# PSUM placement of the hidden-activation transpose in the FFN stage, and the per-slot order of TensorE and ScalarE work around it

A Trainium2 kernel in raw Bass, reviewed for correctness before it was run.

## The reference

~~~python
import numpy as np
import jax
import jax.numpy as jnp
def _softmax(x, axis=-1):
    return jax.nn.softmax(x, axis=axis)
def _gelu(x):
    return jax.nn.gelu(x, approximate=True)
def _silu(x):
    return jax.nn.silu(x)
def _sigmoid(x):
    return jax.nn.sigmoid(x)
def _layernorm(x, axis=-1, eps=1e-05):
    m = jnp.mean(x, axis=axis, keepdims=True)
    v = jnp.var(x, axis=axis, keepdims=True)
    return (x - m) / jnp.sqrt(v + eps)
def _scatter_add(tgt, idx, src, axis=0):
    return tgt.at[idx].add(src)
def _segment_sum(src, seg, n):
    return jax.ops.segment_sum(src, seg, n)
kernel_name = 'mk_xattn_ffn_d1_seqx_r8_e0f634'
def setup_inputs(seed: int=0):
    np.random.seed(seed)
    _w = jnp.asarray
    def _rec_inputs():
        import jax
        import jax.numpy as jnp
        _rk = jax.random.key(seed)
        x = -0.0002928 + 1 * jax.random.normal(jax.random.fold_in(_rk, 1), (128, 64, 128), jnp.float32)
        _lenS = 64 - jax.random.randint(jax.random.fold_in(_rk, 7), (128,), 0, max(1, 64 // 4) + 1, jnp.int32)
        _lenS2 = 64 - jax.random.randint(jax.random.fold_in(_rk, 8), (128,), 0, max(1, 64 // 4) + 1, jnp.int32)
        _ctx_1024P = jax.random.normal(jax.random.fold_in(_rk, 11), (128, 16, 128), jnp.float32)
        _ctx_1024c = jax.random.dirichlet(jax.random.fold_in(_rk, 511), 0.3 * jnp.ones((16,), jnp.float32), (128, 64))
        _ctx_1024t = jnp.einsum('bsk,bkd->bsd', _ctx_1024c, _ctx_1024P)
        _ctx_1024t = _ctx_1024t * jax.lax.rsqrt(jnp.mean(jnp.square(_ctx_1024t)) + 1e-12) * 0.953939
        ctx_1024 = -1.39393e-06 + 0.999914 * (_ctx_1024t + 0.3 * jax.random.normal(jax.random.fold_in(_rk, 611), (128, 64, 128), jnp.float32))
        _validS = jnp.arange(64)[None, :] < _lenS[:, None]
        _validS2 = jnp.arange(64)[None, :] < _lenS2[:, None]
        _causal = jnp.tril(jnp.ones((64, 64), dtype=bool))
        mask_BxS2_bf0 = jnp.logical_not(jnp.ones((128, 64), dtype=bool))
        return (x, ctx_1024, mask_BxS2_bf0)
    x, ctx_1024, mask_BxS2_bf0 = _rec_inputs()
    def _L0_xattn_setup():
        import jax, jax.numpy as jnp
        import numpy as np
        DIM = 128
        HEADS = 16
        DIM_HEAD = 64
        INNER = HEADS * DIM_HEAD
        B, N = (2, 256)
        SCALE = DIM_HEAD ** (-0.5)
        key = jax.random.key(seed)
        ks = jax.random.split(key, 9)
        s_in = 1.0 / np.sqrt(DIM)
        s_inner = 1.0 / np.sqrt(INNER)
        return {'q': jax.random.normal(ks[0], (B, N, DIM), jnp.float32), 'k': jax.random.normal(ks[1], (B, N, DIM), jnp.float32), 'v': jax.random.normal(ks[2], (B, N, DIM), jnp.float32), 'Wq': jax.random.normal(ks[3], (DIM, INNER), jnp.float32) * s_in, 'Wk': jax.random.normal(ks[4], (DIM, INNER), jnp.float32) * s_in, 'Wv': jax.random.normal(ks[5], (DIM, INNER), jnp.float32) * s_in, 'Wo': jax.random.normal(ks[6], (INNER, DIM), jnp.float32) * s_inner, 'bo': jax.random.normal(ks[7], (DIM,), jnp.float32) * s_inner, 'mask': jnp.zeros((B, N), dtype=bool)}
    _L0_xattn_all = _L0_xattn_setup()
    _L0_xattn_in = {k: v for k, v in _L0_xattn_all.items() if k in ('Wq', 'Wk', 'Wv', 'Wo', 'bo')}
    del _L0_xattn_all
    def _L0_ffn_setup():
        import jax, jax.numpy as jnp
        import numpy as np
        HIDDEN = 128
        INNER = 512
        def _weight_quant(w):
            scale = 1.0 / jnp.clip(jnp.mean(jnp.abs(w)), 1e-05)
            wq = jnp.clip(jnp.round(w * scale), -1.0, 1.0) / scale
            return w + jax.lax.stop_gradient(wq - w)
        def _act_quant(x):
            scale = 127.0 / jnp.clip(jnp.max(jnp.abs(x), axis=-1, keepdims=True), 1e-05)
            xq = jnp.clip(jnp.round(x * scale), -128.0, 127.0) / scale
            return x + jax.lax.stop_gradient(xq - x)
        def _bitlinear(x, w):
            return jnp.einsum('bsi,oi->bso', _act_quant(x), _weight_quant(w))
        key = jax.random.key(seed)
        k0, k1, k2, k3 = jax.random.split(key, 4)
        x = jax.random.normal(k0, (4, 256, HIDDEN), dtype=jnp.float32)
        w_gate = jax.random.normal(k1, (INNER, HIDDEN), dtype=jnp.float32) / np.sqrt(HIDDEN)
        w_up = jax.random.normal(k2, (INNER, HIDDEN), dtype=jnp.float32) / np.sqrt(HIDDEN)
        w_down = jax.random.normal(k3, (HIDDEN, INNER), dtype=jnp.float32) / np.sqrt(INNER)
        return {'x': x, 'w_gate': w_gate, 'w_up': w_up, 'w_down': w_down}
    _L0_ffn_all = _L0_ffn_setup()
    _L0_ffn_in = {k: v for k, v in _L0_ffn_all.items() if k in ('w_gate', 'w_up', 'w_down')}
    del _L0_ffn_all
    return {'x': x, 'ctx_1024': ctx_1024, 'mask_BxS2_bf0': mask_BxS2_bf0, 'L0_xattn_Wq': _L0_xattn_in['Wq'], 'L0_xattn_Wk': _L0_xattn_in['Wk'], 'L0_xattn_Wv': _L0_xattn_in['Wv'], 'L0_xattn_Wo': _L0_xattn_in['Wo'], 'L0_xattn_bo': _L0_xattn_in['bo'], 'L0_ffn_w_gate': _L0_ffn_in['w_gate'], 'L0_ffn_w_up': _L0_ffn_in['w_up'], 'L0_ffn_w_down': _L0_ffn_in['w_down']}
def reference(x, ctx_1024, mask_BxS2_bf0, L0_xattn_Wq, L0_xattn_Wk, L0_xattn_Wv, L0_xattn_Wo, L0_xattn_bo, L0_ffn_w_gate, L0_ffn_w_up, L0_ffn_w_down):
    import jax
    import jax.numpy as jnp
    def _L0_xattn_ref(q, k, v, Wq, Wk, Wv, Wo, bo, mask):
        import jax, jax.numpy as jnp
        import numpy as np
        DIM = 128
        HEADS = 16
        DIM_HEAD = 64
        INNER = HEADS * DIM_HEAD
        B, N = (2, 256)
        SCALE = DIM_HEAD ** (-0.5)
        b, n, _ = q.shape
        h, d = (HEADS, DIM_HEAD)
        def split_heads(x):
            return x.reshape(b, n, h, d).transpose(0, 2, 1, 3)
        qh = split_heads(q @ Wq)
        kh = split_heads(k @ Wk)
        vh = split_heads(v @ Wv)
        dots = jnp.einsum('bhid,bhjd->bhij', qh, kh) * SCALE
        mask_value = -jnp.finfo(dots.dtype).max
        dots = jnp.where(mask[:, None, None, :], mask_value, dots)
        causal = jnp.triu(jnp.ones((n, n), dtype=bool), k=1)
        dots = jnp.where(causal[None, None, :, :], mask_value, dots)
        attn = jax.nn.softmax(dots, axis=-1)
        out = jnp.einsum('bhij,bhjd->bhid', attn, vh)
        out = out.transpose(0, 2, 1, 3).reshape(b, n, h * d)
        return out @ Wo + bo
    def _L0_ffn_ref(x, w_gate, w_up, w_down):
        import jax, jax.numpy as jnp
        import numpy as np
        HIDDEN = 128
        INNER = 512
        def _weight_quant(w):
            scale = 1.0 / jnp.clip(jnp.mean(jnp.abs(w)), 1e-05)
            wq = jnp.clip(jnp.round(w * scale), -1.0, 1.0) / scale
            return w + jax.lax.stop_gradient(wq - w)
        def _act_quant(x):
            scale = 127.0 / jnp.clip(jnp.max(jnp.abs(x), axis=-1, keepdims=True), 1e-05)
            xq = jnp.clip(jnp.round(x * scale), -128.0, 127.0) / scale
            return x + jax.lax.stop_gradient(xq - x)
        def _bitlinear(x, w):
            return jnp.einsum('bsi,oi->bso', _act_quant(x), _weight_quant(w))
        gate = jax.nn.silu(_bitlinear(x, w_gate))
        up = _bitlinear(x, w_up)
        return _bitlinear(gate * up, w_down)
    x = x + _L0_xattn_ref(_layernorm(x, axis=-1), ctx_1024, ctx_1024, L0_xattn_Wq, L0_xattn_Wk, L0_xattn_Wv, L0_xattn_Wo, L0_xattn_bo, mask_BxS2_bf0)
    x = x + _L0_ffn_ref(_layernorm(x, axis=-1), L0_ffn_w_gate, L0_ffn_w_up, L0_ffn_w_down)
    return x
_drawn_inputs = setup_inputs
def setup_inputs(seed=0):
    import zlib
    import numpy as np
    out = dict(_drawn_inputs(seed))
    spreads = {}
    factors = {}
    for name, (base, spread) in spreads.items():
        noise = np.random.default_rng([zlib.crc32(name.encode()), seed]).standard_normal(out[name].shape)
        drawn = base * np.exp(spread * noise) if base else spread * noise
        out[name] = jnp.asarray(drawn.astype(out[name].dtype))
    for name, factor in factors.items():
        out[name] = (out[name] * factor).astype(out[name].dtype)
    return out
~~~

## The kernel before

This version passed the check below.

Parts that the change does not touch are left out, as marked.

~~~python
import math
from contextlib import ExitStack
import numpy as np
import concourse.bass as bass
from concourse import mybir
F32 = mybir.dt.float32
F32R = mybir.dt.float32r
BF16 = mybir.dt.bfloat16
U8 = mybir.dt.uint8
ALU = mybir.AluOpType
ACT = mybir.ActivationFunctionType
AX = mybir.AxisListType.X
P = 128
FLT_MAX = float(np.finfo(np.float32).max)
ROUND = 1.5 * 2.0**23
EPS_LN = 1e-5
EPS_Q = 1e-5
QMAX = 127.0
def build(nc, x, ctx, mask, wq, wk, wv, wo, bo, w_gate, w_up, w_down, ident, causal, chooser, out):
    B, S, D = x.shape
    INNER = wq.shape[1]
    DH = 64
    H = INNER // DH
    HP = H // 2
    F = w_gate.shape[0]
    FB = F // P
    PAIRS = B * S // P
    GP = 4
    GROUPS = PAIRS // GP
    BODY = 2 * GP
    BODIES = PAIRS // BODY
    BANK = 512
    SCALE = DH ** -0.5
    assert D == P and 2 * S == P and H == 16 and PAIRS % BODY == 0 and F == BANK
    tok = lambda a: a.rearrange("b s d -> (b s) d").rearrange("(g q p) d -> g p q d", q=GP, p=P)
    x_g, ctx_g, out_g = tok(x), tok(ctx), tok(out)
    with ExitStack() as es:
        sb = lambda name, shape, dt=F32: es.enter_context(nc.sbuf_tensor(name, shape, dt))
        sem = lambda name: es.enter_context(nc.semaphore(name))
        ps = lambda name, n: es.enter_context(nc.psum_tensor(name, [P, n * BANK], F32))
        ps_s = ps("ps_s", 2)
        ps_kv = ps("ps_kv", 2)
        ps_a = ps("ps_a", 1)
        ps_b = ps("ps_b", 1)
        ps_h = ps_b[:, 0:F // 2].bitcast(BF16)
        ps_g = ps("ps_g", 1)
        ps_u = ps("ps_u", 1)
        ps_x = ps_u[:, 0:P]
        id_sb = sb("id_sb", [P, P])
        causal_sb = sb("causal_sb", [P, S])
        bo_sb = sb("bo_sb", [P, D])
        m_hi = sb("m_hi", [P, 2, HP, D], F32R)
        m_lo = sb("m_lo", [P, 2, HP, D], F32R)
        n_hi = sb("n_hi", [P, 2, HP, D], F32R)
        n_lo = sb("n_lo", [P, 2, HP, D], F32R)
        wg_t = sb("wg_t", [P, F], BF16)
        wu_t = sb("wu_t", [P, F], BF16)
        wd_t = sb("wd_t", [P, FB, D], BF16)
        ws = sb("ws", [P, 3])
        ws_rec = sb("ws_rec", [P, 3])
        ws_half = sb("ws_half", [P, 1])
        neg_half = sb("neg_half", [P, 1])
        neg_round = sb("neg_round", [P, 1])
        bias_sb = sb("bias_sb", [P, PAIRS, S])
        ctx_in = [sb(f"ctx_in{i}", [P, GP, D]) for i in range(2)]
        x_in = [sb(f"x_in{i}", [P, GP, D]) for i in range(2)]
        x_res = [sb(f"x_res{i}", [P, GP, D]) for i in range(2)]
        xn = [sb(f"xn{i}", [P, GP, D]) for i in range(2)]
        xn_t = [sb(f"xn_t{i}", [P, GP * P]) for i in range(2)]
        ct_hi = [sb(f"ct_hi{i}", [P, GP * P], F32R) for i in range(2)]
        ct_lo = [sb(f"ct_lo{i}", [P, GP * P], F32R) for i in range(2)]
        kp = [sb(f"kp{i}", [P, H, GP * P]) for i in range(2)]
        x1 = [sb(f"x1_{i}", [P, GP, D]) for i in range(2)]
        vp = [sb(f"vp{i}", [P, 2, HP, D]) for i in range(2)]
        prob = [sb(f"prob{i}", [P, H, S]) for i in range(2)]
        prob_t = sb("prob_t", [P, HP, P])
        row_max = [sb(f"row_max{i}", [P, H]) for i in range(2)]
        row_sum = sb("row_sum", [P, H])
        row_rec = [sb(f"row_rec{i}", [P, H]) for i in range(2)]
        st1, mv1, ve1, rs1 = sb("st1", [P, 6]), sb("mv1", [P, 2]), sb("ve1", [P, 1]), sb("rs1", [P, 1])
        st2, mv2, ve2, rs2 = sb("st2", [P, 6]), sb("mv2", [P, 2]), sb("ve2", [P, 1]), sb("rs2", [P, 1])
        xn2 = sb("xn2", [P, D])
        xq = sb("xq", [P, D])
        xq_t = sb("xq_t", [P, P], BF16)
        amax2, clip2, qs2 = sb("amax2", [P, 1]), sb("clip2", [P, 1]), sb("qs2", [P, 1])
        g_half = sb("g_half", [P, 4])
        h_scale = sb("h_scale", [P, 4])
        o_scale = sb("o_scale", [P, 4])
        tanh_sb = sb("tanh_sb", [P, F])
        gated = sb("gated", [P, F])
        hid = sb("hid", [P, F])
        hid_q = sb("hid_q", [P, F])
        hid_b = sb("hid_b", [P, F], BF16)
        id_bf = sb("id_bf", [P, P], BF16)
        hid_t = sb("hid_t", [P, FB, P], BF16)
        amax3, clip3, rec3, qs3 = (sb(n, [P, 1]) for n in ("amax3", "clip3", "rec3", "qs3"))
        scratch = kp[1][:, :, :].rearrange("p a b -> p (a b)")
        cut = lambda i, n=1024: scratch[:, i * 1024:i * 1024 + n]
        w_raw = [cut(0), cut(1), cut(2)]
        w_t = [cut(3 + i).rearrange("p (a d) -> p a d", d=D) for i in range(3)]
        wo_sb = cut(6).rearrange("p (a d) -> p a d", d=D)
        f_raw = vp[1][:, :, :, :].rearrange("p b a e -> p (b a e)")[:, 0:3 * F].rearrange("p (w f) -> p w f", w=3)
        tern = [hid, hid_q, gated]
        ones_sb = xn2
        f_sum = row_sum
        spare = kp[0][0:2, :, :].rearrange("p a b -> p (a b)")
        mask_bf = spare[:, 2048:4096].bitcast(BF16)
        mask_u8 = spare[:, 4096:5120].bitcast(U8)
        choose_f = sb("choose_f", [2, P])
        choose = sb("choose", [2, P], BF16)
        wqkv_in = [sem(f"w{n}_in") for n in "kqv"]
        wo_in, ffn_in, id_in, mask_in, small_in, bo_in = (sem(n) for n in (
            "wo_in", "ffn_in", "id_in", "mask_in", "small_in", "bo_in"))
        ctx_loaded = [sem(f"ctx_loaded{i}") for i in range(2)]
        x_loaded = [sem(f"x_loaded{i}") for i in range(2)]
        xres_loaded = [sem(f"xres_loaded{i}") for i in range(2)]
        stored = [sem(f"stored{i}") for i in range(2)]
        const_set, absum_done, mean_ready, mean_done, tern_step = (sem(n) for n in (
            "const_set", "absum_done", "mean_ready", "mean_done", "tern_step"))
        wt_ready, wt_evac, tern_t, tern_evac = (sem(n) for n in (
            "wt_ready", "wt_evac", "tern_t", "tern_evac"))
        m_ready, m_hi_done, m_lo_done, n_ready, n_hi_done, n_lo_done = (sem(n) for n in (
            "m_ready", "m_hi_done", "m_lo_done", "n_ready", "n_hi_done", "n_lo_done"))
        mask_step, maskrow_ready, bias_done = sem("mask_step"), sem("maskrow_ready"), sem("bias_done")
        ctxt_ready, xnt_ready, k_ready, v_ready, scores_ready = (sem(n) for n in (
            "ctxt_ready", "xnt_ready", "k_ready", "v_ready", "scores_ready"))
        pt_ready, attn_ready, xqt_ready, gate_ready, up_ready, ht_ready, down_ready = (sem(n) for n in (
            "pt_ready", "attn_ready", "xqt_ready", "gate_ready", "up_ready", "ht_ready", "down_ready"))
        ctxt_evac, xnt_evac, k_evac, v_evac, pt_evac, xqt_evac, ht_evac, exp_done, tanh_done = (sem(n) for n in (
            "ctxt_evac", "xnt_evac", "k_evac", "v_evac", "pt_evac", "xqt_evac", "ht_evac", "exp_done", "tanh_done"))
        ctlo_ready, biased, max_done, sum_step, ln1_step, xn_ready = (sem(n) for n in (
            "ctlo_ready", "biased", "max_done", "sum_step", "ln1_step", "xn_ready"))
        x1_done, ln2_step, xq_ready, h_step, hq_ready, hb_ready, x2_done = (sem(n) for n in (
            "x1_done", "ln2_step", "xq_ready", "h_step", "hq_ready", "hb_ready", "x2_done"))
        shifted, normed, rstd1_done, rstd2_done, xres_ready = (sem(n) for n in (
            "shifted", "normed", "rstd1_done", "rstd2_done", "xres_ready"))
        HEADS_BY_PARITY = [*range(0, H, 2), *range(1, H, 2)]
        LN1_STEPS, LN2_STEPS, H_STEPS = 3, 9, 7
        def live(it, c, back=0):
            return not isinstance(it, int) or 0 <= BODY * it + c - back < PAIRS
        def group_ahead(it, c, n):
            return not isinstance(it, int) or 2 * it + c // GP + n < GROUPS
        def first(it, c):
            return isinstance(it, int) and it == 0 and c == 0
        def v_bank(it, c, u):
            return (2, 0, 0, 2)[u] if group_ahead(it, c, 1) else (2, 0, 1, 3)[u]
        def slots(eng, slot, tail):
            for c in range(BODY):
# ... lines 149 to 156 left out
        def _(sp):
# ... lines 158 to 175 left out
            def group(it, par):
                g = 2 * it + par
                dyn = lambda v, k: v[g + k] if isinstance(it, int) else v[bass.ds(g + k, 1)].rearrange(
                    "o p q d -> (o p) q d")
                if group_ahead(it, par * GP, 2):
                    sp.wait_ge(xn_ready, GP * g + GP)
                    sp.dma_start(x_in[par][:], dyn(x_g, 2)).then_inc(x_loaded[par], 16)
                    sp.wait_ge(ctxt_ready, g + 1)
                    sp.dma_start(ctx_in[par][:], dyn(ctx_g, 2)).then_inc(ctx_loaded[par], 16)
                if group_ahead(it, par * GP, 1):
                    if not isinstance(it, int) or g:
                        sp.wait_ge(x1_done, GP * g)
                    sp.dma_start(x_res[1 - par][:], dyn(x_g, 1)).then_inc(xres_loaded[1 - par], 16)
                if not isinstance(it, int) or g:
                    sp.wait_ge(x2_done, GP * g)
                    sp.dma_start(dyn(out_g, -1), x1[1 - par][:]).then_inc(stored[1 - par], 16)
# ... lines 192 to 205 left out
        def _(pe):
            mm = nc.tensor.matmul
            banks = [ps_s[:, 0:BANK], ps_s[:, BANK:], ps_kv[:, 0:BANK], ps_kv[:, BANK:],
                     ps_a[:, :], ps_b[:, :], ps_g[:, :], ps_u[:, :]]
            pe.wait_ge(mask_step, 2)
            for k in range(8):
                mm(banks[k], choose[:], mask_bf[:, k * BANK:(k + 1) * BANK],
                   start=True, stop=True).then_inc(maskrow_ready, 1)
            def transpose_ctx(par, dst):
                for k in range(GP):
# ... lines 216 to 234 left out
            for par in range(2):
                r = slice(DH * par, DH * par + DH)
                for half in range(2):
                    for k in range(4):
                        a = 4 * half + k
                        t = mm(banks[2 * par + half][:, k * P:(k + 1) * P], w_t[0][r, a, :], w_t[1][r, a, :],
                               start=True, stop=True)
                    t.then_inc(m_ready, 1)
            def transpose_x(par):
# ... lines 244 to 246 left out
            def k_unit(h, par, dst):
                hi, lo = m_hi[:, h % 2, h // 2, :], m_lo[:, h % 2, h // 2, :]
                mm(dst, hi, ct_hi[par][:], start=True, stop=False)
                mm(dst, hi, ct_lo[par][:], start=False, stop=False)
                mm(dst, lo, ct_hi[par][:], start=False, stop=True).then_inc(k_ready, 1)
            pe.wait_ge(ctlo_ready, 1)
            pe.wait_ge(bias_done, 8)
            for n, h in enumerate(HEADS_BY_PARITY):
# ... lines 255 to 262 left out
                if n == 8:
                    pe.wait_ge(absum_done, 3)
                    pe.wait_ge(const_set, 4)
                    mm(ps_kv[:, 0:3], ones_sb[:], f_sum[:, 0:3], start=True, stop=True).then_inc(mean_ready, 1)
                if n == 12:
                    pe.wait_ge(ctx_loaded[1], 16)
                    transpose_ctx(1, ps_b)
                    pe.wait_ge(xn_ready, 2 * GP)
                    pe.wait_ge(xnt_evac, 1)
# ... lines 272 to 275 left out
            def rest_of_setup():
# ... lines 277 to 286 left out
                for par in range(2):
                    r = slice(DH * par, DH * par + DH)
                    for half in range(2):
                        if par == 1:
                            pe.wait_ge(ctlo_ready, 2)
                            pe.wait_ge(xnt_evac, 2)
                        for k in range(4):
                            a = 4 * half + k
                            t = mm(banks[(6, 4)[par] + half][:, k * P:(k + 1) * P], w_t[2][r, a, :], wo_sb[r, a, :],
                                   start=True, stop=True)
                        t.then_inc(n_ready, 1)
                pe.wait_ge(tern_evac, 2)
                transpose_ternary(2, banks[3])
            def slot(it, c):
                s = BODY * it + c
                g, q, par = 2 * it + c // GP, c % GP, c // GP % 2
                def v_quarter(u):
                    v_dst = banks[v_bank(it, c, u)]
                    if live(it, c):
                        if first(it, c):
                            pe.wait_ge(n_lo_done, u + 1)
                        if u == 0 and live(it, c, 1):
                            pe.wait_ge(v_evac, 8 * s)
                        elif u == 1:
                            pe.wait_ge(biased, s + 1)
                        elif u and group_ahead(it, c, 1):
                            pe.wait_ge(v_evac, 8 * s + (4, 2)[u == 3])
                        h2, half = u // 2, u % 2
                        hi, lo = (w[:, h2, 4 * half:4 * half + 4, :].rearrange("p a e -> p (a e)") for w in (n_hi, n_lo))
                        cols = slice(q * P, q * P + P)
                        mm(v_dst, ct_hi[par][:, cols], hi, start=True, stop=False)
                        mm(v_dst, ct_hi[par][:, cols], lo, start=False, stop=False)
                        mm(v_dst, ct_lo[par][:, cols], hi, start=False, stop=True).then_inc(v_ready, 1)
                def k_quarter(u):
                    k_dst = banks[3] if u in (0, 3) else banks[1]
                    if live(it, c) and group_ahead(it, c, 1):
                        if first(it, c) and u == 0:
                            pe.wait_ge(tern_evac, 3)
                        if u != 1:
                            pe.wait_ge(k_evac, 16 + 4 * s + (0, None, 2, 1)[u])
                        k_unit(4 * q + u, 1 - par, k_dst)
                if live(it, c):
                    if q == 0:
                        pe.wait_ge(k_evac, 16 * g + 16)
                        pe.wait_ge(xnt_evac, g + 1)
                    if first(it, c):
                        pe.wait_ge(mean_done, 1)
                    if live(it, c, 1):
                        pe.wait_ge(v_evac, 8 * s - 2)
                        if not isinstance(it, int) or group_ahead(it, c - 1, 1):
                            pe.wait_ge(k_evac, 16 + 4 * s - 1)
                    for half in range(2):
                        for b in range(2):
                            cols = slice(q * P + b * S, q * P + b * S + S)
                            t = mm(ps_s[b * S:(b + 1) * S, half * BANK:(half + 1) * BANK], xn_t[par][:, cols],
                                   kp[par][:, half * 8:half * 8 + 8, cols], start=True, stop=True)
                    t.then_inc(scores_ready, 1)
                if first(it, c):
                    rest_of_setup()
                early = q == 0 and group_ahead(it, c, 1)
                if early:
                    v_quarter(0)
                if live(it, c, 2):
                    if live(it, c, 3):
                        pe.wait_ge(h_step, H_STEPS * (s - 3) + 2)
                    pe.wait_ge(xq_ready, s - 1)
                    nc.tensor.transpose(ps_x, xq[:], id_sb[:]).then_inc(xqt_ready, 1)
                if live(it, c) and q == 0 and group_ahead(it, c, 1):
                    pe.wait_ge(ctlo_ready, g + 2)
                    pe.wait_ge(xnt_evac, g + 2)
                if live(it, c, 3):
                    pe.wait_ge(hb_ready, s - 2)
                    for k in range(FB):
                        t = nc.tensor.transpose(ps_h[:, k * P:(k + 1) * P], hid_b[:, k * P:(k + 1) * P], id_bf[:])
                    t.then_inc(ht_ready, 1)
                def prob_transposes(half, dst):
                    for k in range(4):
                        a = 4 * half + k
                        t = nc.tensor.transpose(
                            dst[:, k * P:(k + 1) * P],
                            prob[(c - 1) % 2][:, 2 * a:2 * a + 2, :].rearrange("p h j -> p (h j)"), id_sb[:])
                    t.then_inc(pt_ready, 1)
                if live(it, c, 1):
                    pe.wait_ge(normed, 2 * s - 1)
                    if live(it, c, 2):
                        pe.wait_ge(x1_done, s - 1)
                    prob_transposes(0, ps_a)
                if live(it, c, 2):
                    pe.wait_ge(xqt_evac, s - 1)
                    mm(ps_g[:, :], xq_t[:], wg_t[:], start=True, stop=True).then_inc(gate_ready, 1)
                    mm(ps_u[:, :], xq_t[:], wu_t[:], start=True, stop=True).then_inc(up_ready, 1)
                if not early:
                    v_quarter(0)
                if live(it, c, 1):
                    pe.wait_ge(normed, 2 * s)
                    if live(it, c, 3):
                        pe.wait_ge(ht_evac, s - 2)
                    prob_transposes(1, ps_b)
                k_quarter(0)
                if live(it, c, 3):
                    pe.wait_ge(ht_evac, s - 2)
                    if live(it, c, 1):
                        pe.wait_ge(pt_evac, 2 * s - 1)
                    for k in range(FB):
                        t = mm(ps_a[:, D:2 * D], hid_t[:, k, :], wd_t[:, k, :], start=(k == 0), stop=(k == FB - 1))
                    t.then_inc(down_ready, 1)
                v_quarter(1)
                k_quarter(1)
                if live(it, c, 1):
                    pe.wait_ge(pt_evac, 2 * s)
                    pe.wait_ge(v_evac, 8 * s)
                    if live(it, c, 3):
                        pe.wait_ge(x2_done, s - 2)
                    for a in range(HP):
                        for b in range(2):
                            t = mm(ps_a[b * S:(b + 1) * S, 0:D], prob_t[:, a, b * S:(b + 1) * S],
                                   vp[(c - 1) % 2][:, b, a, :], start=(a == 0), stop=(a == HP - 1))
                    t.then_inc(attn_ready, 1)
                v_quarter(2)
                k_quarter(2)
                k_quarter(3)
                v_quarter(3)
                if live(it, c) and q == GP - 1 and group_ahead(it, c, 2):
                    pe.wait_ge(ctx_loaded[par], 16 * (it + 2))
                    pe.wait_ge(xn_ready, GP * g + 3 * GP)
                    pe.wait_ge(x1_done, s)
                    transpose_ctx(par, ps_b)
                    transpose_x(par)
            slots(pe, slot, 4 - 1)
        @block.scalar
        def _(act):
            copy = lambda dst, src, **kw: nc.scalar.activation(dst, src, ACT.Copy, **kw)
            banks = [ps_s[:, 0:BANK], ps_s[:, BANK:], ps_kv[:, 0:BANK], ps_kv[:, BANK:],
                     ps_a[:, :], ps_b[:, :], ps_g[:, :], ps_u[:, :]]
            flat = lambda t: t.rearrange("p a d -> p (a d)")
            def take_ctx(par, g, src=ps_b):
                act.wait_ge(ctxt_ready, g + 1)
                copy(ct_hi[par][:], src[:, :]).then_inc(ctxt_evac, 1)
            def take_weights(w):
                for half in range(2):
                    act.wait_ge(wt_ready, 2 * w + half + 1)
                    copy(flat(w_t[w][:, 4 * half:4 * half + 4, :]), banks[2 * w + half]).then_inc(wt_evac, 1)
            take_weights(0)
            take_weights(1)
            take_ctx(0, 0, ps_g)
            take_weights(2)
            for k in range(4):
                act.wait_ge(m_ready, k + 1)
                copy(flat(m_hi[:, k // 2, 4 * (k % 2):4 * (k % 2) + 4, :]), banks[k], scale=SCALE).then_inc(m_hi_done, 1)
            def take_x(par, g):
                act.wait_ge(xnt_ready, g + 1)
                copy(xn_t[par][:], ps_a[:, :]).then_inc(xnt_evac, 1)
            def take_k(par, h, n, bank):
                act.wait_ge(k_ready, n)
                copy(kp[par][:, h, :], banks[bank]).then_inc(k_evac, 1)
            for n, h in enumerate(HEADS_BY_PARITY):
                if n == 4:
                    take_x(0, 0)
                if n == 12:
                    take_ctx(1, 1)
                    take_x(1, 1)
                take_k(0, h, n + 1, (6, 7, 0, 1)[n % 4])
            def rest_of_setup():
                def take_ternary(w, dst):
                    act.wait_ge(tern_t, w + 1)
                    copy(dst, banks[(2, 3, 3)[w]]).then_inc(tern_evac, 1)
                take_ternary(0, wg_t[:, :])
                take_ternary(1, wu_t[:, :])
                for k in range(4):
                    act.wait_ge(n_ready, k + 1)
                    copy(flat(n_hi[:, k // 2, 4 * (k % 2):4 * (k % 2) + 4, :]),
                         banks[(6, 7, 4, 5)[k]]).then_inc(n_hi_done, 1)
                exponential(0, 0)
                take_ternary(2, flat(wd_t[:, :, :]))
            def exponential(s, c):
                act.wait_ge(shifted, s + 1)
                nc.scalar.activation(prob[c % 2][:], prob[c % 2][:], ACT.Exp).then_inc(exp_done, 1)
            def slot(it, c):
                s = BODY * it + c
                g, q, par = 2 * it + c // GP, c % GP, c // GP % 2
                def take_v(u):
                    if live(it, c):
                        h2, half = u // 2, u % 2
                        act.wait_ge(v_ready, 4 * s + u + 1)
                        for b in range(2):
                            copy(flat(vp[c % 2][h2 * S:(h2 + 1) * S, b, 4 * half:4 * half + 4, :]),
                                 banks[v_bank(it, c, u)][b * S:(b + 1) * S, :]).then_inc(v_evac, 1)
                def take_k_quarter(u):
                    if live(it, c) and group_ahead(it, c, 1):
                        take_k(1 - par, 4 * q + u, 16 + 4 * s + u + 1, (3, 1, 1, 3)[u])
                def take_probs(half, src):
                    if live(it, c, 1):
                        act.wait_ge(pt_ready, 2 * s - 1 + half)
                        copy(flat(prob_t[:, 4 * half:4 * half + 4, :]), src[:, :]).then_inc(pt_evac, 1)
                if first(it, c):
                    rest_of_setup()
                if live(it, c, 2):
                    act.wait_ge(xqt_ready, s - 1)
                    copy(xq_t[:], ps_x, bias=-ROUND).then_inc(xqt_evac, 1)
                if live(it, c, 3):
                    act.wait_ge(ht_ready, s - 2)
                    copy(flat(hid_t[:, :, :]), ps_h[:, :]).then_inc(ht_evac, 1)
                take_probs(0, ps_a)
                if live(it, c, 2):
                    act.wait_ge(gate_ready, s - 1)
                    act.wait_ge(ln2_step, LN2_STEPS * (s - 1))
                    nc.scalar.activation(tanh_sb[:], ps_g[:, :], ACT.Tanh,
                                         scale=g_half[:, (c - 2) % 4:(c - 2) % 4 + 1]).then_inc(tanh_done, 1)
                if group_ahead(it, c, 1):
                    take_v(0)
                    take_probs(1, ps_b)
                else:
                    take_probs(1, ps_b)
                    take_v(0)
                take_k_quarter(0)
                take_v(1)
                if live(it, c) and not first(it, c):
                    exponential(s, c)
                take_k_quarter(1)
                take_v(2)
                take_k_quarter(2)
                take_k_quarter(3)
                take_v(3)
                if live(it, c) and q == GP - 1 and group_ahead(it, c, 2):
                    take_ctx(par, g + 2)
                    take_x(par, g + 2)
            slots(act, slot, 3)
        @block.vector
        def _(dve):
            v = nc.vector
            v.memset(ones_sb[:], 1.0).then_inc(const_set, 1)
            v.memset(neg_half[:], -0.5).then_inc(const_set, 1)
            v.memset(neg_round[:], -ROUND).then_inc(const_set, 1)
            banks = [ps_s[:, 0:BANK], ps_s[:, BANK:], ps_kv[:, 0:BANK], ps_kv[:, BANK:],
                     ps_a[:, :], ps_b[:, :], ps_g[:, :], ps_u[:, :]]
            flat = lambda t: t.rearrange("p a d -> p (a d)")
            dve.wait_ge(mask_in, 16)
            v.tensor_copy(mask_bf, mask_u8).then_inc(mask_step, 1)
            dve.wait_ge(small_in, 32)
            v.tensor_copy(choose[:], choose_f[:]).then_inc(mask_step, 1)
            dve.wait_ge(id_in, 16)
            v.tensor_copy(id_bf[:], id_sb[:]).then_inc(const_set, 1)
            for k in range(8):
                dve.wait_ge(maskrow_ready, k + 1)
                n = BANK // S
                v.scalar_tensor_tensor(bias_sb[:, k * n:(k + 1) * n, :],
                                       banks[k].rearrange("p (n j) -> p n j", j=S), -FLT_MAX,
                                       causal_sb[:].rearrange("p (o j) -> p o j", o=1).broadcast_to([P, n, S]),
                                       ALU.mult, ALU.min).then_inc(bias_done, 1)
            def ln1_stats(par, q, t, first):
                if first is not None:
                    dve.wait_ge(x_loaded[par], first)
                v.bn_stats(st1[:], x_in[par][:, q, :]).then_inc(ln1_step, 1)
            def ln1_aggregate(t):
                v.bn_aggr(mv1[:], st1[:]).then_inc(ln1_step, 1)
                dve.wait_ge(ln1_step, LN1_STEPS * t + 2)
                v.tensor_scalar(ve1[:], mv1[:, 1:2], EPS_LN, None, ALU.add).then_inc(ln1_step, 1)
            def ln1_apply(par, q, t):
                dve.wait_ge(rstd1_done, t + 1)
                v.tensor_scalar(xn[par][:, q, :], x_in[par][:, q, :], mv1[:, 0:1], rs1[:],
                                ALU.subtract, ALU.mult).then_inc(xn_ready, 1)
            def split_ctx(par, g, src=ps_b):
                dve.wait_ge(ctxt_evac, g + 1)
                v.tensor_tensor(ct_lo[par][:], src[:, :], ct_hi[par][:].bitcast(F32), ALU.subtract).then_inc(ctlo_ready, 1)
            def low_part(dst, src, hi, factor, done):
                v.scalar_tensor_tensor(flat(dst), src, factor, flat(hi).bitcast(F32),
                                       ALU.mult, ALU.subtract).then_inc(done, 1)
            def m_low(k):
                dve.wait_ge(m_hi_done, k + 1)
                half = slice(4 * (k % 2), 4 * (k % 2) + 4)
                low_part(m_lo[:, k // 2, half, :], banks[k], m_hi[:, k // 2, half, :], SCALE, m_lo_done)
            def first_ln1(par, q, meanwhile=None):
                t = GP * par + q
                ln1_stats(par, q, t, 16 if q == 0 else None)
                dve.wait_ge(ln1_step, LN1_STEPS * t + 1)
                ln1_aggregate(t)
                if meanwhile is not None:
                    m_low(meanwhile)
                ln1_apply(par, q, t)
            for q in range(GP):
                if q == 2:
                    split_ctx(0, 0, ps_g)
                first_ln1(0, q, (None, None, 0, 1)[q])
            m_low(2)
            m_low(3)
            dve.wait_ge(ffn_in, 48)
            for w in range(3):
                v.tensor_reduce(f_sum[:, w:w + 1], f_raw[:, w, :], AX, ALU.add,
                                apply_absolute_value=True).then_inc(absum_done, 1)
            for q in range(GP):
                first_ln1(1, q)
            dve.wait_ge(mean_ready, 1)
            v.tensor_scalar(ws[:], ps_kv[:, 0:3], 1.0 / (F * D), EPS_Q, ALU.mult, ALU.max).then_inc(mean_done, 1)
            dve.wait_ge(mean_done, 1)
            v.reciprocal(ws_rec[:], ws[:]).then_inc(mean_done, 1)
            v.tensor_scalar(ws_half[:], ws[:, 0:1], 0.5, None, ALU.mult).then_inc(mean_done, 1)
            dve.wait_ge(mean_done, 3)
            for w in range(3):
# ... lines 585 to 596 left out
            def slot(it, c):
                s = BODY * it + c
                g, q, par = 2 * it + c // GP, c % GP, c // GP % 2
                if live(it, c) and q == 0 and group_ahead(it, c, 1) and not first(it, c):
                    split_ctx(1 - par, g + 1)
                if live(it, c):
                    dve.wait_ge(scores_ready, s + 1)
                    pair_bias = bias_sb[:, s:s + 1, :] if isinstance(it, int) else bias_sb[:, bass.ds(s, 1), :]
                    v.tensor_tensor(prob[c % 2][:], ps_s[:, :].rearrange("p (h j) -> p h j", j=S),
                                    pair_bias.broadcast_to([P, H, S]), ALU.add).then_inc(biased, 1)
                    dve.wait_ge(biased, s + 1)
                    v.tensor_reduce(row_max[c % 2][:], prob[c % 2][:], AX, ALU.max).then_inc(max_done, 1)
                if first(it, c):
                    rest_of_setup()
                ffn, ahead = live(it, c, 2), live(it, c) and group_ahead(it, c, 2)
                kf, f = (c - 2) % 4, H_STEPS * (s - 2)
                if ahead:
                    ln1_stats(par, q, s + BODY, 16 * (it + 2) if q == 0 else None)
                    dve.wait_ge(ln1_step, LN1_STEPS * (s + BODY) + 1)
                if ffn:
# ... lines 617 to 627 left out
                if ffn:
                    dve.wait_ge(h_step, f + 1)
                    dve.wait_ge(up_ready, s - 1)
                    v.tensor_tensor(hid[:], gated[:], ps_u[:, :], ALU.mult).then_inc(h_step, 1)
                if ffn:
                    dve.wait_ge(h_step, f + 2)
                    v.tensor_reduce(amax3[:], hid[:], AX, ALU.max, apply_absolute_value=True).then_inc(h_step, 1)
                    dve.wait_ge(h_step, f + 3)
                    v.tensor_scalar(clip3[:], amax3[:], h_scale[:, kf:kf + 1], EPS_Q, ALU.mult, ALU.max).then_inc(h_step, 1)
# ... lines 637 to 647 left out
                if live(it, c, 1):
# ... lines 649 to 651 left out
                    if kn == 0:
                        if isinstance(it, int):
                            gd = (s - 1) // GP
                            dve.wait_ge(xres_ready, gd + 1)
                            if gd >= 2:
                                dve.wait_ge(stored[gd % 2], 16 * (gd // 2))
                        else:
                            dve.wait_ge(xres_ready, 2 * it + d // GP + 1)
                            dve.wait_ge(stored[d // GP], 16 * it)
# ... lines 661 to 677 left out
                if live(it, c, 1):
                    dve.wait_ge(rstd2_done, s)
                    v.tensor_scalar(xn2[:], x1_d, mv2[:, 0:1], rs2[:], ALU.subtract, ALU.mult).then_inc(ln2_step, 1)
                    dve.wait_ge(ln2_step, n + 4)
                    v.tensor_reduce(amax2[:], xn2[:], AX, ALU.max, apply_absolute_value=True).then_inc(ln2_step, 1)
                    dve.wait_ge(ln2_step, n + 5)
                    v.tensor_scalar(clip2[:], amax2[:], EPS_Q, 1.0 / QMAX, ALU.max, ALU.mult).then_inc(ln2_step, 1)
# ... lines 685 to 696 left out
        def _(pool):
# ... lines 698 to 710 left out
            def slot(it, c):
                s = BODY * it + c
                q, par = c % GP, c // GP % 2
                rows = lambda t: t[:].rearrange("p (h o) -> p h o", o=1).broadcast_to([P, H, S])
                if live(it, c) and q == 0:
                    residual(par, 2 * it + par, 16 * (it + 1))
                if live(it, c):
                    pool.wait_ge(max_done, s + 1)
                    p.tensor_tensor(prob[c % 2][:], prob[c % 2][:], rows(row_max[c % 2]),
                                    ALU.subtract).then_inc(shifted, 1)
                if live(it, c) and group_ahead(it, c, 2):
                    pool.wait_ge(ln1_step, LN1_STEPS * (s + BODY + 1))
                    rstd(rs1, ve1, rstd1_done)
# ... lines 724 to 731 left out
                if live(it, c):
                    pool.wait_ge(sum_step, 2 * s + 2)
                    for half in range(2):
                        heads = slice(8 * half, 8 * half + 8)
                        p.tensor_tensor(prob[c % 2][:, heads, :], prob[c % 2][:, heads, :],
                                        rows(row_rec[c % 2])[:, heads, :], ALU.mult).then_inc(normed, 1)
            slots(pool, slot, 3)
_INS = ["x", "ctx_1024", "mask_BxS2_bf0", "L0_xattn_Wq", "L0_xattn_Wk", "L0_xattn_Wv", "L0_xattn_Wo",
        "L0_xattn_bo", "L0_ffn_w_gate", "L0_ffn_w_up", "L0_ffn_w_down"]
def kernel(**inputs):
# ... lines 742 to 748 left out
    S = inputs["x"].shape[1]
# ... lines 750 to 753 left out
    for name, a in arrays.items():
        args.append(nc.dram_tensor(name, a.shape, mybir.dt.from_np(a.dtype), kind="ExternalInput").ap())
    out = nc.dram_tensor("out", inputs["x"].shape, F32, kind="ExternalOutput").ap()
# ... lines 757 to 760 left out
~~~

## The change

The hidden-activation transposes (`ps_h`) move out of `ps_b` into free columns of `ps_u`, beside `ps_x`. `ps_b` then serves the second half of the probability transposes without waiting for the hidden evacuation. TensorE can therefore issue both probability halves back to back, followed by the gate, up and down matmuls. ScalarE's evacuations are reordered too, so that its queue meets both probability halves before the gate result, in the order TensorE produces them.

~~~diff
--- before.py
+++ after.py
@@ -41,12 +41,12 @@
         ps_s = ps("ps_s", 2)
         ps_kv = ps("ps_kv", 2)
         ps_a = ps("ps_a", 1)
         ps_b = ps("ps_b", 1)
-        ps_h = ps_b[:, 0:F // 2].bitcast(BF16)
         ps_g = ps("ps_g", 1)
         ps_u = ps("ps_u", 1)
         ps_x = ps_u[:, 0:P]
+        ps_h = ps_u[:, P:P + F // 2].bitcast(BF16)
         id_sb = sb("id_sb", [P, P])
         causal_sb = sb("causal_sb", [P, S])
         bo_sb = sb("bo_sb", [P, D])
         m_hi = sb("m_hi", [P, 2, HP, D], F32R)
@@ -370,27 +370,26 @@
                     pe.wait_ge(normed, 2 * s - 1)
                     if live(it, c, 2):
                         pe.wait_ge(x1_done, s - 1)
                     prob_transposes(0, ps_a)
+                    pe.wait_ge(normed, 2 * s)
+                    prob_transposes(1, ps_b)
+                if not early:
+                    v_quarter(0)
                 if live(it, c, 2):
                     pe.wait_ge(xqt_evac, s - 1)
                     mm(ps_g[:, :], xq_t[:], wg_t[:], start=True, stop=True).then_inc(gate_ready, 1)
-                    mm(ps_u[:, :], xq_t[:], wu_t[:], start=True, stop=True).then_inc(up_ready, 1)
-                if not early:
-                    v_quarter(0)
-                if live(it, c, 1):
-                    pe.wait_ge(normed, 2 * s)
                     if live(it, c, 3):
                         pe.wait_ge(ht_evac, s - 2)
-                    prob_transposes(1, ps_b)
-                k_quarter(0)
+                    mm(ps_u[:, :], xq_t[:], wu_t[:], start=True, stop=True).then_inc(up_ready, 1)
                 if live(it, c, 3):
                     pe.wait_ge(ht_evac, s - 2)
                     if live(it, c, 1):
                         pe.wait_ge(pt_evac, 2 * s - 1)
                     for k in range(FB):
                         t = mm(ps_a[:, D:2 * D], hid_t[:, k, :], wd_t[:, k, :], start=(k == 0), stop=(k == FB - 1))
                     t.then_inc(down_ready, 1)
+                k_quarter(0)
                 v_quarter(1)
                 k_quarter(1)
                 if live(it, c, 1):
                     pe.wait_ge(pt_evac, 2 * s)
@@ -486,18 +485,17 @@
                 if live(it, c, 3):
                     act.wait_ge(ht_ready, s - 2)
                     copy(flat(hid_t[:, :, :]), ps_h[:, :]).then_inc(ht_evac, 1)
                 take_probs(0, ps_a)
+                if group_ahead(it, c, 1) and q == 0:
+                    take_v(0)
+                take_probs(1, ps_b)
                 if live(it, c, 2):
                     act.wait_ge(gate_ready, s - 1)
                     act.wait_ge(ln2_step, LN2_STEPS * (s - 1))
                     nc.scalar.activation(tanh_sb[:], ps_g[:, :], ACT.Tanh,
                                          scale=g_half[:, (c - 2) % 4:(c - 2) % 4 + 1]).then_inc(tanh_done, 1)
-                if group_ahead(it, c, 1):
-                    take_v(0)
-                    take_probs(1, ps_b)
-                else:
-                    take_probs(1, ps_b)
+                if not (group_ahead(it, c, 1) and q == 0):
                     take_v(0)
                 take_k_quarter(0)
                 take_v(1)
                 if live(it, c) and not first(it, c):
~~~

## The check

The check is the build for the chip, then a run in the instruction-level simulator with its race detector on. The run must end, and the outputs must be finite and agree with the reference within bounds. The ways it can end:

A. it passes
B. a data race: two accesses to the same memory (SBUF, PSUM or DRAM) that nothing orders, a PSUM bank conflict among them
C. a semaphore race: a wait that different increments can meet, or an increment or clear that is not ordered with a wait and can change what the wait sees
D. deadlock or hang: instructions wait on each other for ever, whether the build finds the cycle, the simulator stops, or the run times out
E. NaN or inf turns up in an output or on the way
F. wrong values: finite, but they differ from the reference by more than the check allows
G. a read of memory that was never written or still holds another tile's data, or an access out of bounds
H. the build refuses the kernel: no space, an operand or instruction that the hardware rules do not allow, or a check of the builder such as low-precision accumulation
I. the chip stops the program with an error

## The review, before the run

**Least trusted place: the `ps_u` bank between `ps_x` and `ps_h`.** After the change one 2 KiB bank holds, apart from its uses in setup, three things:
- `ps_x`, fp32 columns 0–127.
- `ps_h`, columns 128–383.
- The up product, all 512 columns.

For a slot with `live(it, c, 3)`, first at s = 3, TensorE runs this sequence:
1. It waits `h_step >= 7*(s-3)+2` and `xq_ready >= s-1`, transposes into `ps_x`, and raises `xqt_ready` to s-1 = 2.
2. When q == 0 and another group is ahead, it waits `ctlo_ready` and `xnt_evac`. At s = 3 (q = 3) this is skipped.
3. It waits `hb_ready >= s-2` = 1 and issues four transposes into `ps_h`.

ScalarE wakes on `xqt_ready >= 2` and runs `copy(xq_t[:], ps_x, bias=-ROUND).then_inc(xqt_evac, 1)`. That is a read of the bank which step 3 writes, on all four partition quadrants.

The first TensorE wait on that read is `pe.wait_ge(xqt_evac, s - 1)`, and it stands only before the gate matmul, after `ps_h` and both probability halves. `hb_ready >= s-2` concerns pair s-3, whose gate and up ran in slot s-1, so it cannot imply ScalarE's slot-s read. The producer of `hid_b` is in omitted lines, but the pair index already rules out that dependency.

The bytes are disjoint but the bank is not. The Trainium skill's "PSUM — Partial Sum Buffer" says a TensorE write and a ScalarE read in one bank and quadrant collide even at disjoint columns. Before the change `ps_h` was in `ps_b`, so the pair could not meet. The old code also honours the bank rule elsewhere. Attention into `ps_a[:, 0:D]` waits `x2_done >= s-2`, although VectorE's read of the down product is in columns D:2D.

Overlap is also likely in time. If `hb_ready` is already met, the `ps_h` transposes follow `ps_x` immediately, just as ScalarE is released.

**Checked and found safe**
- Up product over `ps_x` and `ps_h`: it follows `xqt_evac >= s-1` and the added `ht_evac >= s-2`.
- `ps_h` against VectorE's read of the previous up product: `h_step` orders it. In the last tail slot, which has no `ps_x`, `hb_ready` implies that read was done.
- `ps_b`, second probability half: the previous evacuation is covered by `pt_evac >= 2*(s-1)` before attention in slot s-1. Context transposes are covered by `ctlo_ready >= g+2` at q == 0.
- `ps_a`: down still waits `pt_evac >= 2*s-1`, and attention still waits for `pt_evac` and `x2_done`.
- `ps_g`: VectorE's earlier use is covered by the `h_step` wait, and ScalarE's tanh runs before that.
- `v_quarter(0)`: the early form is used when q == 0 and a group is ahead. ScalarE's new condition is the same, and `v_ready` still counts four per pair.
- `k_quarter(0)` after down: the order among K units and the `k_ready` and `k_evac` thresholds are unchanged. K unit 1 still follows V unit 1, which waits `biased >= s+1`.
- Deadlock: `normed >= 2*s` needs only slot s-1 work on the other engines. ScalarE takes `ps_x`, `ps_h` and both probability halves before tanh, and TensorE issues them before gate. No new cycle was found.
- Layout: `ps_h` is 512 bf16 elements starting at byte 512 of the bank, ending at byte 1536. It is aligned and in bounds. A nonzero-offset bitcast is already used by `mask_bf`.
- Accumulation: no open group in `ps_u` spans the bf16 transposes. The up matmul starts and stops in one instruction.
- Numerics: the arithmetic and operands are unchanged.

The remaining doubt is whether the detector judges PSUM by bank or only by bytes. By bytes alone the change looks correct. The missing order would be supplied by waiting `xqt_evac >= s-1` before the `ps_h` transposes whenever `live(it, c, 2)` holds.

Chances: A 17%, B 74%, C 2%, D 3%, E 1%, F 1%, G 1%, H 1%, I 0%.

Forecast: B

## The result

The version failed with a data race.

~~~text
PsumBankConflict: PSUM bank conflict (core 0): Activation READ(ps_u) and the earlier PE WRITE(ps_u) both use PSUM bank 7, partitions 0-31, and nothing orders them: the earlier instruction is PE instruction #285 and engine Activation is only synchronized with PE instructions through #281. Two engines may not access one 2048-byte PSUM bank within the same 32-partition quadrant at the same time, reads included and whether or not their bytes overlap (here partitions 0-127 on PE and 0-127 on Activation): the bank is one single-ported RAM per partition and the hardware does not arbitrate. On trn2 the NEFF runs to completion and NRT reports TRAINIUM_NC_ERROR_TYPE_PSUM_COLLISION (NRT_EXEC_COMPLETED_WITH_ERR, code 1004), a colliding read can return corrupted data and a colliding Activation or DVE write is mostly dropped; measured for every pairing of a PE write, an Activation read or write and a DVE read or write in one block, clean across quadrants and across banks. Order the two with a semaphore wait, or put them on different banks. (neuron-cc's scheduler fences such pairs, in a pass concourse does not run; Tile serializes the accesses to each PSUM bank.)
Prior Instruction I-542 :  PE Matmult out=[dt.bfloat16@ps_u_set+640:[[1024, 128], [1, 128]]] in=[dt.bfloat16@id_bf_set:[[128, 128], [1, 128]], dt.bfloat16@hid_b_set+384:[[512, 128], [1, 128]]] start_tensor_calc=True stop_tensor_calc=True is_transpose=True tile_size=(128, 128) tile_position=(0, 0)  update:S[ht_ready]++1
Current Instruction I-2803 : ACT Activation wait:S[xqt_ready]>=2 out=[dt.bfloat16@xq_t_set:[[128, 128], [1, 128]]] in=[dt.float32@ps_u_set:[[512, 128], [1, 128]], -12582912, 1, 0] func=ActivationFunctionType.Copy  update:S[xqt_evac]++1
~~~

## The repair

A later version passed the same check. Against the failing version:

~~~diff
--- before.py
+++ after.py
@@ -38,20 +38,20 @@
         sb = lambda name, shape, dt=F32: es.enter_context(nc.sbuf_tensor(name, shape, dt))
         sem = lambda name: es.enter_context(nc.semaphore(name))
         ps = lambda name, n: es.enter_context(nc.psum_tensor(name, [P, n * BANK], F32))
         ps_s = ps("ps_s", 2)
         ps_kv = ps("ps_kv", 2)
         ps_a = ps("ps_a", 1)
         ps_b = ps("ps_b", 1)
         ps_g = ps("ps_g", 1)
         ps_u = ps("ps_u", 1)
+        ps_h = ps_g[:, 0:F // 2].bitcast(BF16)
         ps_x = ps_u[:, 0:P]
-        ps_h = ps_u[:, P:P + F // 2].bitcast(BF16)
         id_sb = sb("id_sb", [P, P])
         causal_sb = sb("causal_sb", [P, S])
         bo_sb = sb("bo_sb", [P, D])
         m_hi = sb("m_hi", [P, 2, HP, D], F32R)
         m_lo = sb("m_lo", [P, 2, HP, D], F32R)
         n_hi = sb("n_hi", [P, 2, HP, D], F32R)
         n_lo = sb("n_lo", [P, 2, HP, D], F32R)
         wg_t = sb("wg_t", [P, F], BF16)
         wu_t = sb("wu_t", [P, F], BF16)
@@ -371,21 +371,21 @@
                     if live(it, c, 2):
                         pe.wait_ge(x1_done, s - 1)
                     prob_transposes(0, ps_a)
                     pe.wait_ge(normed, 2 * s)
                     prob_transposes(1, ps_b)
                 if not early:
                     v_quarter(0)
                 if live(it, c, 2):
                     pe.wait_ge(xqt_evac, s - 1)
-                    mm(ps_g[:, :], xq_t[:], wg_t[:], start=True, stop=True).then_inc(gate_ready, 1)
                     if live(it, c, 3):
                         pe.wait_ge(ht_evac, s - 2)
+                    mm(ps_g[:, :], xq_t[:], wg_t[:], start=True, stop=True).then_inc(gate_ready, 1)
                     mm(ps_u[:, :], xq_t[:], wu_t[:], start=True, stop=True).then_inc(up_ready, 1)
                 if live(it, c, 3):
                     pe.wait_ge(ht_evac, s - 2)
                     if live(it, c, 1):
                         pe.wait_ge(pt_evac, 2 * s - 1)
                     for k in range(FB):
                         t = mm(ps_a[:, D:2 * D], hid_t[:, k, :], wd_t[:, k, :], start=(k == 0), stop=(k == FB - 1))
                     t.then_inc(down_ready, 1)
                 k_quarter(0)
~~~

## Which parts matter

Each of these was run through the same check:

- only the part of the repair at lines 47 to 48 (from `ps_x = ps_u[:, 0:P]`) of the failing version: failed with a data race ("PsumBankConflict: PSUM bank conflict (core 0): PE WRITE(ps_g) and the earlier Activation READ(ps_g) both use PSUM bank 6, partitions 0-31, and nothing orders them: the earlier instruction is Activation instruction #84 and engine PE is only synchronized with Activation instructions through #83. Two engines may not access one 2048-byte PSUM bank within the same 32-partition quadrant at the same time, reads included and whether or not their bytes overlap (here partitions 0-127 on Activation and 0-127 on PE): the bank is one single-ported RAM per partition a")
- only the part of the repair at lines 380 to 383 (from `mm(ps_g[:, :], xq_t[:], wg_t[:], start=True, stop=True).then_inc(gate_`) of the failing version: failed with a data race, as before

## Why

**The fault.** The change puts `ps_h` into the bank that already holds `ps_x`:

`ps_x = ps_u[:, 0:P]`
`ps_h = ps_u[:, P:P + F // 2].bitcast(BF16)`

The bytes are disjoint, but both lie in the one 2 KiB bank of `ps_u`. A slot with `live(it, c, 2)` and `live(it, c, 3)` writes both on TensorE and reads both on ScalarE.

TensorE's code order in a slot with `live(it, c, 3)` and `live(it, c, 2)`:
1. `nc.tensor.transpose(ps_x, xq[:], id_sb[:]).then_inc(xqt_ready, 1)`
2. `pe.wait_ge(hb_ready, s - 2)`
3. Four transposes into `ps_h`, the last raising `ht_ready`.
4. Only later, before the gate matmul, `pe.wait_ge(xqt_evac, s - 1)`.

ScalarE waits `act.wait_ge(xqt_ready, s - 1)` and runs `copy(xq_t[:], ps_x, bias=-ROUND)`. Step 1 releases that read, and nothing makes step 3 wait for it. `hb_ready` at s-2 belongs to pair s-3, one pair older than the pair in `ps_x`.

**The message fits.** The Activation waits `S[xqt_ready]>=2`. Since s-1 = 2, this is s = 3, the first slot in which `live(it, c, 3)` holds. The PE output starts at bf16 element 640. `ps_h` starts at fp32 column 128, which is bf16 element 256, and 640 = 256 + 3·128, so this is k = 3. Its input `hid_b_set+384` and its update of `ht_ready` agree. It is PE #285, while ScalarE is synchronised through #281. Four transposes after the `ps_x` transpose account for exactly that gap, so #281 is taken to be the `ps_x` transpose.

Before the change `ps_h` was in `ps_b`. The order of steps 1 to 4 was the same and did no harm, because the two tensors lay in different banks.

**The repair.** `ps_h = ps_g[:, 0:F // 2].bitcast(BF16)` takes the transposes out of `ps_u`, so the unordered pair no longer shares a bank. Reuse of `ps_g` after the previous slot's gate is covered at least for the tanh read. `hb_ready` at s-2 means the hidden values of pair s-3 are finished, and they need that tanh.

The new bank needs its own order, and the second half of the repair gives it. The whole `ps_g` bank is overwritten by the gate matmul, so `pe.wait_ge(ht_evac, s - 2)` moves ahead of it. Together the two parts passed.

The parts decide what each does:
- The bank move alone failed on `ps_g`: a PE write against an earlier Activation read #84, with PE synchronised through #83. ScalarE copies `ps_x` and then `ps_h`, and the gate waited only for the first copy, so #83 and #84 are very likely those two.
- The moved wait alone failed with a data race as before, since `ps_x` and `ps_h` still share a bank.

Both parts are needed, and they are a cure: one separates the banks, the other adds a real semaphore order. The reordered probability halves, the moved `v_quarter(0)` and `k_quarter(0)` and ScalarE's new order stay in the passing version, so they are not the cause.

A smaller repair would keep `ps_h` in `ps_u` and wait `xqt_evac` at s-1 before the `ps_h` transposes whenever `live(it, c, 2)` holds. ScalarE's copy of `ps_x` needs no later TensorE work in the slot. Not run.

The evidence does not show whether the two accesses overlapped in time. On that point the report says that nothing orders them.

## On a chip

It can do harm on a chip. The Trainium skill's "PSUM — Partial Sum Buffer" reports that a TensorE write meeting a ScalarE read in one bank and quadrant raises `PSUM_COLLISION` (status 1004) and that colliding reads mostly return wrong data, disjoint columns included; here that could corrupt `xq_t`. Whether the two instructions would overlap in a given run depends on timing that nothing shown measures.

## The review in hindsight

The review named the fault, the bank, the two instructions and the first slot, s = 3, and chose B. The deciding step was to list TensorE's waits between the write of `ps_x` and the writes of `ps_h`. It then showed that `hb_ready` at s-2 concerns pair s-3 and "cannot imply ScalarE's slot-s read". That closed the one wait that might have supplied the order.

It also judged by bank rather than by bytes, from the skill page and from the existing `x2_done` wait on `ps_a`. The tool message confirms that reading with "whether or not their bytes overlap".

One statement went further than the evidence: "Overlap is also likely in time". It rested on its own stated condition that `hb_ready` is already met, and on ScalarE being already idle at its wait, and nothing shown supports either. The report names the last `ps_h` transpose as the earlier access, and shows missing order, not overlap. The forecast did not depend on this.

Its proposed extra `xqt_evac` wait differs from the repair that passed and has not been run.

## What to carry to other kernels

When a PSUM tensor moves into free columns of another tensor's bank, list every engine's accesses to the whole bank and find a semaphore order for each pair on different engines, reads included. An instruction order that was safe with two banks may have no wait for one. Moving a tensor to yet another bank needs the same list again: here the bank move alone raced with the gate matmul until the `ht_evac` wait was moved ahead of it.
